# A change to a kernel

A Trainium2 kernel in raw Bass. Each change is traced through the code before it is run; then its result is given, and at the end why.

## The inputs

The reference program's inputs, by name, type and shape:

~~~text
dense_ctx: float32 [1024, 16]
ids: int32 [1024, 39]
tbl_0: float32 [12500, 16]
tbl_1: float32 [125000, 16]
tbl_2: float32 [1250, 16]
tbl_3: float32 [1250, 16]
tbl_4: float32 [12500, 16]
tbl_5: float32 [1000, 16]
tbl_6: float32 [1250, 16]
tbl_7: float32 [12500, 16]
tbl_8: float32 [12500, 16]
tbl_9: float32 [125000, 16]
tbl_10: float32 [1250, 16]
tbl_11: float32 [12500, 16]
tbl_12: float32 [12500, 16]
tbl_13: float32 [125000, 16]
tbl_14: float32 [12500, 16]
tbl_15: float32 [1250, 16]
tbl_16: float32 [1250, 16]
tbl_17: float32 [1250, 16]
tbl_18: float32 [1000, 16]
tbl_19: float32 [1250, 16]
tbl_20: float32 [12500, 16]
tbl_21: float32 [12500, 16]
tbl_22: float32 [125000, 16]
tbl_23: float32 [125000, 16]
tbl_24: float32 [125000, 16]
tbl_25: float32 [1250, 16]
tbl_26: float32 [125000, 16]
tbl_27: float32 [125000, 16]
tbl_28: float32 [125000, 16]
tbl_29: float32 [1250, 16]
tbl_30: float32 [1250, 16]
tbl_31: float32 [1000, 16]
tbl_32: float32 [1250, 16]
tbl_33: float32 [125000, 16]
tbl_34: float32 [12500, 16]
tbl_35: float32 [1000, 16]
tbl_36: float32 [1250, 16]
tbl_37: float32 [12500, 16]
tbl_38: float32 [125000, 16]
W_top1: float32 [272, 512]
b_top1: float32 [512]
W_top2: float32 [512, 256]
b_top2: float32 [256]
W_top3: float32 [256, 1]
L0_rec_W0: float32 [1521, 128]
L0_rec_W1: float32 [4992, 128]
~~~

## The kernel

This version passes the check below.

~~~python
import concourse.bass as bass
from concourse import mybir
from contextlib import ExitStack
BATCH, FIELDS, DIM, CIN = 1024, 39, 16, 128
DENSE, HID1, HID2 = 16, 512, 256
P = 128
PAIR = 2
PAIRS = BATCH // (P * PAIR)
COLS = 512
CHUNK_B = COLS // DIM
TILE_CHUNKS = P // CHUNK_B
CHUNKS = PAIR * TILE_CHUNKS
PAIR_B = PAIR * P
BLOCKS = COLS // P
BLOCK_B = P // DIM
GW = FIELDS + 1
SPLIT = 3
SR = SPLIT * FIELDS
SHIFTS = [(0, 17, 12), (6, 5, 38), (7, 35, 28), (14, 22, 14), (10, 16, 28)]
PRODUCTS = [(0, 1), (0, 2), (1, 2), (0, 3), (1, 3), (1, 4), (2, 4)]
REPS, PRODS = len(SHIFTS), len(PRODUCTS)
KEPT = 3
STEPS = [(1, 0, 1, 0), (2, 0, 2, 1), (3, 0, 2, 3), (4, 1, 2, 5)]
NSTEP = len(STEPS)
STEP_OF = [s for s, (_, _, n, _) in enumerate(STEPS) for _ in range(n)]
PREP, TAIL = 2, 1 + HID1 // P + HID2 // P + 1
def build(nc, ids, tables, sel, ident, block_mask, w0a, w0b, w1, dense_t, wt1, b1, wt2, b2, wt3, out):
    fp32, bf16, i32 = mybir.dt.float32, mybir.dt.bfloat16, mybir.dt.int32
    ALU, ACT = mybir.AluOpType, mybir.ActivationFunctionType
    M1, M2 = HID1 // P, HID2 // P
    ctx = ExitStack()
    with ctx:
        def sb(name, shape, dt=fp32):
            return ctx.enter_context(nc.sbuf_tensor(name, shape, dt))
        def pb(name, shape, dt=fp32):
            return ctx.enter_context(nc.psum_tensor(name, shape, dt))
        def sem(name):
            return ctx.enter_context(nc.semaphore(name))
        ids_all = sb("ids_all", [P, PAIR * PAIRS, FIELDS], i32)
        ids_tile = sb("ids_tile", [P, PAIR, FIELDS], i32)
        emb = sb("emb", [P, PAIR, FIELDS, DIM])
        rest = sb("rest", [P, DIM, FIELDS])
        parts = sb("parts", [P, PAIR, DIM, SPLIT, FIELDS], bf16)
        parts_t = sb("parts_t", [SR, PAIR, P, DIM], bf16)
        kept = sb("kept", [SR, 2, KEPT, COLS])
        prod = sb("prod", [SR, 2, PRODS, COLS])
        x1 = sb("x1", [P, 2, COLS])
        x1_t = sb("x1_t", [P, 2, BLOCKS, CIN])
        emb_diag = sb("emb_diag", [P, 2, BLOCKS, BLOCK_B, GW])
        gram = sb("gram", [P, GW, PAIR_B])
        z12 = sb("z12", [P, 2, PAIR_B])
        dense_sb = sb("dense_sb", [DENSE, PAIR_B])
        h1 = sb("h1", [P, M1, PAIR_B])
        h2 = sb("h2", [P, M2, PAIR_B])
        y_sb = sb("y_sb", [1, PAIR_B])
        sel_f = sb("sel_f", [SR, REPS, SR])
        sel_b = sb("sel_b", [SR, REPS, SR], bf16)
        id_f = sb("id_f", [P, P])
        id_b = sb("id_b", [P, P], bf16)
        mask = sb("mask", [P, BLOCK_B])
        w0 = sb("w0", [SR, PRODS, CIN])
        w0_b = sb("w0_b", [SR, PRODS, CIN])
        w1_sb = sb("w1_sb", [P, FIELDS, CIN])
        wt1_z = sb("wt1_z", [P, 2, HID1])
        wt1_d = sb("wt1_d", [DENSE, HID1])
        b1_sb = sb("b1_sb", [P, M1])
        wt2_sb = sb("wt2_sb", [P, M1, HID2])
        b2_sb = sb("b2_sb", [P, M2])
        wt3_sb = sb("wt3_sb", [P, M2])
        rep_ps = [pb(f"rep_ps{i}", [P, COLS]) for i in range(2)]
        x1_ps = pb("x1_ps", [P, COLS])
        x1_t_ps = pb("x1_t_ps", [P, BLOCKS, CIN])
        emb_t_ps = pb("emb_t_ps", [P, BLOCKS, P])
        gram_ps = [pb(f"gram_ps{i}", [P, COLS]) for i in range(2)]
        misc_ps = pb("misc_ps", [P, 2, PAIR_B])
        parts_ps = misc_ps[:, :, :].rearrange("p a b -> p (a b)").bitcast(bf16)\
            .rearrange("p (d b) -> p d b", b=P)
        HALF_D = DIM // PREP
        ids_loaded, sel_loaded, id_loaded, mask_loaded = (sem(n) for n in (
            "ids_loaded", "sel_loaded", "id_loaded", "mask_loaded"))
        w0_loaded, w1_loaded, top_loaded = sem("w0_loaded"), sem("w1_loaded"), sem("top_loaded")
        dense_loaded, y_stored = sem("dense_loaded"), sem("y_stored")
        ids_copied = sem("ids_copied")
        gathering = sem("gathering")
        gathered = [sem(f"gathered{h}") for h in range(PAIR)]
        sel_ready, w0_ready = sem("sel_ready"), sem("w0_ready")
        diag_ones = sem("diag_ones")
        split_steps = sem("split_steps")
        parts_turned = sem("parts_turned")
        parts_t_ready = sem("parts_t_ready")
        rep_ready = sem("rep_ready")
        rep_copied = sem("rep_copied")
        multiplied = sem("multiplied")
        x1_ready, x1_copied = sem("x1_ready"), sem("x1_copied")
        x1_turned, emb_turned = sem("x1_turned"), sem("emb_turned")
        x1_t_copied, diag_ready = sem("x1_t_copied"), sem("diag_ready")
        gram_ready, gram_copied = sem("gram_ready"), sem("gram_copied")
        tail_ready, tail_copied = sem("tail_ready"), sem("tail_copied")
        block = ctx.enter_context(nc.Block())
        @block.sync
        def _(sp):
            sp.dma_start(ids_all[:, :, :], ids.rearrange("(t p) f -> p t f", p=P)).then_inc(ids_loaded, 16)
            sp.dma_start(id_f[:, :], ident).then_inc(id_loaded, 16)
            sp.dma_start(sel_f[:, :, :], sel).then_inc(sel_loaded, 16)
            sp.dma_start(w0[:, :, :], w0a).then_inc(w0_loaded, 16)
            sp.dma_start(w0_b[:, :, :], w0b).then_inc(w0_loaded, 16)
            sp.dma_start(mask[:, :], block_mask).then_inc(mask_loaded, 16)
            sp.dma_start(w1_sb[:, :, :], w1.rearrange("(m n) o -> n m o", n=CIN)).then_inc(w1_loaded, 16)
            sp.dma_start(wt1_z[:, :, :],
                         wt1[0:2 * P, :].rearrange("(k p) n -> p k n", p=P)).then_inc(top_loaded, 16)
            sp.dma_start(wt1_d[:, :], wt1[2 * P:2 * P + DENSE, :]).then_inc(top_loaded, 16)
            sp.dma_start(wt2_sb[:, :, :], wt2.rearrange("(k p) n -> p k n", p=P)).then_inc(top_loaded, 16)
            sp.dma_start(b1_sb[:, :], b1).then_inc(top_loaded, 16)
            sp.dma_start(b2_sb[:, :], b2).then_inc(top_loaded, 16)
            sp.dma_start(wt3_sb[:, :], wt3).then_inc(top_loaded, 16)
            sp.dma_start(dense_sb[:, :], dense_t[:, 0:PAIR_B]).then_inc(dense_loaded, 16)
            def store(p, pair_slice):
                sp.wait_ge(tail_copied, TAIL * p)
                sp.dma_start(out[pair_slice, :].rearrange("b a -> a b"), y_sb[:, :]).then_inc(y_stored, 16)
                sp.wait_ge(y_stored, 16 * p)
            with sp.Fori(1, PAIRS) as p:
                store(p, bass.ds((p - 1) * PAIR_B, PAIR_B))
                sp.dma_start(dense_sb[:, :], dense_t[:, bass.ds(p * PAIR_B, PAIR_B)]).then_inc(dense_loaded, 16)
            sp.wait_ge(tail_copied, TAIL * PAIRS)
            sp.dma_start(out[(PAIRS - 1) * PAIR_B:, :].rearrange("b a -> a b"), y_sb[:, :]).then_inc(y_stored, 16)
            sp.wait_ge(y_stored, 16 * PAIRS)
        @block.gpsimd
        def _(pool):
            pool.wait_ge(ids_loaded, 16)
            def gather(p, h, first):
                if not first:
                    pool.wait_ge(gathered[h], 16 * FIELDS * p)
                src = ids_all[:, h, :] if first else ids_all[:, bass.ds(p * PAIR + h, 1), :]\
                    .rearrange("p a f -> p (a f)")
                nc.gpsimd.tensor_copy(ids_tile[:, h, :], src).then_inc(ids_copied, 1)
                pool.wait_ge(ids_copied, p * PAIR + h + 1)
                if not first:
                    pool.wait_ge(split_steps, 4 * (p * PAIR - PAIR + h + 1))
                pool.sem_inc(gathering, 1)
                for f in range(FIELDS):
                    pool.indirect_dma_start(emb[:, h, f, :], None, tables[f],
                                            bass.IndirectOffsetOnAxis(ap=ids_tile[:, h, f:f + 1], axis=0)
                                            ).then_inc(gathered[h], 16)
            for h in range(PAIR):
                gather(0, h, True)
            with pool.Fori(1, PAIRS) as p:
                for h in range(PAIR):
                    gather(p, h, False)
        @block.vector
        def _(dve):
            def split(p, h, first):
                base = 4 * (p * PAIR + h)
                dve.wait_ge(gathered[h], 16 * FIELDS * (p + 1))
                if not first:
                    dve.wait_ge(parts_t_ready, PREP * (p * PAIR - PAIR + h + 1))
                e = emb[:, h, :, :].rearrange("p f d -> p d f")
                nc.vector.tensor_copy(parts[:, h, :, 0, :], e).then_inc(split_steps, 1)
                dve.wait_ge(split_steps, base + 1)
                nc.vector.tensor_tensor(rest[:, :, :], e, parts[:, h, :, 0, :], ALU.subtract).then_inc(split_steps, 1)
                dve.wait_ge(split_steps, base + 2)
                nc.vector.tensor_copy(parts[:, h, :, 1, :], rest[:, :, :]).then_inc(split_steps, 1)
                dve.wait_ge(split_steps, base + 3)
                nc.vector.tensor_tensor(parts[:, h, :, 2, :], rest[:, :, :], parts[:, h, :, 1, :],
                                        ALU.subtract).then_inc(split_steps, 1)
            def multiply(k, c, s, reuse):
                r, a, n, i = STEPS[s]
                dve.wait_ge(rep_ready, k * REPS + r + 1)
                dve.wait_ge(rep_copied, k * KEPT + min(r + 1, KEPT))
                if s == 0 and reuse:
                    dve.wait_ge(x1_ready, k - 1)
                o, x = prod[:, c % 2, i:i + n, :], kept[:, c % 2, a:a + n, :]
                y = rep_ps[(c * REPS + r) % 2][0:SR, None, :].broadcast_to([SR, n, COLS])
                nc.vector.tensor_tensor(o, x, y, ALU.mult).then_inc(multiplied, 1)
            def diagonal(k, c, reuse):
                dve.wait_ge(emb_turned, k + 1)
                if reuse:
                    dve.wait_ge(gram_ready, (k - 1) * BLOCKS)
                e = emb_t_ps[:, :, None, 0:FIELDS].broadcast_to([P, BLOCKS, BLOCK_B, FIELDS])
                m = mask[:, None, :, None].broadcast_to([P, BLOCKS, BLOCK_B, FIELDS])
                nc.vector.tensor_tensor(emb_diag[:, c % 2, :, :, 0:FIELDS], e, m, ALU.mult).then_inc(diag_ready, 1)
            def step(p, c, first, last):
                k, more = p * CHUNKS + c, not (last and c == CHUNKS - 1)
                for s in range(NSTEP):
                    if more:
                        multiply(k + 1, c + 1, s, not (first and c == 0))
                    if s == 1:
                        diagonal(k, c, not (first and c <= 1))
                if c == 1:
                    split(p, 1, first)
                if c == 1 + TILE_CHUNKS and not last:
                    split(p + 1, 0, False)
            dve.wait_ge(sel_loaded, 16)
            nc.vector.tensor_copy(sel_b[:, :, :], sel_f[:, :, :]).then_inc(sel_ready, 1)
            dve.wait_ge(id_loaded, 16)
            nc.vector.tensor_copy(id_b[:, :], id_f[:, :]).then_inc(sel_ready, 1)
            dve.wait_ge(mask_loaded, 16)
            for c in range(2):
                nc.vector.tensor_copy(emb_diag[:, c, :, :, FIELDS],
                                      mask[:, None, :].broadcast_to([P, BLOCKS, BLOCK_B])).then_inc(diag_ones, 1)
            dve.wait_ge(w0_loaded, 32)
            nc.vector.tensor_tensor(w0[:, :, :], w0[:, :, :], w0_b[:, :, :], ALU.add).then_inc(w0_ready, 1)
            split(0, 0, True)
            for s in range(NSTEP):
                multiply(0, 0, s, False)
            for c in range(CHUNKS):
                step(0, c, True, False)
            with dve.Fori(1, PAIRS - 1) as p:
                for c in range(CHUNKS):
                    step(p, c, False, False)
            for c in range(CHUNKS):
                step(PAIRS - 1, c, False, True)
        @block.scalar
        def _(act):
            def copy_rep(k, c, r, reuse):
                act.wait_ge(rep_ready, k * REPS + r + 1)
                if reuse and r == 0:
                    act.wait_ge(multiplied, (k - 1) * NSTEP)
                    act.wait_ge(emb_turned, k - 1)
                nc.scalar.copy(kept[:, c % 2, r, :], rep_ps[(c * REPS + r) % 2][0:SR, :]).then_inc(rep_copied, 1)
            def copy_x1(k, c, reuse):
                act.wait_ge(x1_ready, k + 1)
                if reuse:
                    act.wait_ge(x1_turned, k - 1)
                nc.scalar.copy(x1[:, c % 2, :], x1_ps[:, :]).then_inc(x1_copied, 1)
            def copy_x1_t(k, c, reuse):
                act.wait_ge(x1_turned, k + 1)
                if reuse:
                    act.wait_ge(gram_ready, (k - 1) * BLOCKS)
                nc.scalar.copy(x1_t[:, c % 2, :, :], x1_t_ps[:, :, :]).then_inc(x1_t_copied, 1)
            def copy_gram(k, c, q):
                act.wait_ge(gram_ready, k * BLOCKS + q + 1)
                b0 = (c % CHUNKS) * CHUNK_B + q * BLOCK_B
                nc.scalar.copy(gram[:, :, b0:b0 + BLOCK_B],
                               gram_ps[q % 2][:, 0:BLOCK_B * GW].rearrange("p (b m) -> p m b", m=GW)
                               ).then_inc(gram_copied, 1)
            def prep(tile, h, g):
                act.wait_ge(parts_turned, tile * PREP + g + 1)
                nc.scalar.copy(parts_t[:, h, :, g * HALF_D:(g + 1) * HALF_D],
                               parts_ps[0:SR, :, :].rearrange("p d b -> p b d")).then_inc(parts_t_ready, 1)
            def cin2(q):
                act.wait_ge(tail_ready, q * TAIL + 1)
                nc.scalar.copy(z12[:, 0, :], gram[:, FIELDS, :])
                nc.scalar.copy(z12[:, 1, :], misc_ps[:, 0, :]).then_inc(tail_copied, 1)
            def relu(q, dst, bias, n, at):
                for m in range(n):
                    act.wait_ge(tail_ready, q * TAIL + at + m + 1)
                    nc.scalar.activation(dst[:, m, :], misc_ps[:, 0, :], ACT.Relu,
                                         bias=bias[:, m:m + 1]).then_inc(tail_copied, 1)
            def result(q):
                act.wait_ge(tail_ready, (q + 1) * TAIL)
                act.wait_ge(dense_loaded, 16 * (q + 1))
                nc.scalar.copy(y_sb[0:1, :], misc_ps[0:1, 0, :]).then_inc(tail_copied, 1)
            def step(p, c, first, last):
                k, more, back = p * CHUNKS + c, not (last and c == CHUNKS - 1), not (first and c == 0)
                if more:
                    for r in range(KEPT):
                        copy_rep(k + 1, c + 1, r, not (first and c == 0))
                if back:
                    copy_x1_t(k - 1, c + 1, not (first and c <= 2))
                if not first and c == 1:
                    cin2(p - 1)
                if c == 2:
                    for g in range(PREP):
                        prep(p * PAIR + 1, 1, g)
                if not first and c == 3:
                    relu(p - 1, h1, b1_sb, M1, 1)
                if not first and c == 4:
                    relu(p - 1, h2, b2_sb, M2, 1 + M1)
                if not first and c == 5:
                    result(p - 1)
                if not last and c == 6:
                    for g in range(PREP):
                        prep(p * PAIR + 2, 0, g)
                if not first and c == 1:
                    act.wait_ge(tail_copied, (p - 1) * TAIL + 1)
                if back:
                    for q in range(2):
                        copy_gram(k - 1, c + CHUNKS - 1, q)
                copy_x1(k, c, not (first and c <= 1))
                if back:
                    for q in range(2, BLOCKS):
                        copy_gram(k - 1, c + CHUNKS - 1, q)
            act.wait_ge(top_loaded, 6 * 16)
            for g in range(PREP):
                prep(0, 0, g)
            for r in range(KEPT):
                copy_rep(0, 0, r, False)
            for c in range(CHUNKS):
                step(0, c, True, False)
            with act.Fori(1, PAIRS - 1) as p:
                for c in range(CHUNKS):
                    step(p, c, False, False)
            for c in range(CHUNKS):
                step(PAIRS - 1, c, False, True)
            copy_x1_t(PAIRS * CHUNKS - 1, CHUNKS - 1, True)
            for q in range(BLOCKS):
                copy_gram(PAIRS * CHUNKS - 1, CHUNKS - 1, q)
            cin2(PAIRS - 1)
            relu(PAIRS - 1, h1, b1_sb, M1, 1)
            relu(PAIRS - 1, h2, b2_sb, M2, 1 + M1)
            result(PAIRS - 1)
        @block.tensor
        def _(pe):
            def replicate(k, c, r, reuse):
                if r >= 2:
                    pe.wait_ge(rep_copied, k * KEPT + r - 1)
                    if r > 2:
                        pe.wait_ge(multiplied, k * NSTEP + r - 2)
                elif reuse:
                    pe.wait_ge(multiplied, (k - 1) * NSTEP + r + 3)
                b0 = (c % TILE_CHUNKS) * CHUNK_B
                rhs = parts_t[:, (c // TILE_CHUNKS) % PAIR, b0:b0 + CHUNK_B, :].rearrange("p b d -> p (b d)")
                nc.tensor.matmul(rep_ps[(c * REPS + r) % 2][0:SR, :], sel_b[:, r, :], rhs,
                                 start=True, stop=True).then_inc(rep_ready, 1)
            def cin1(k, c, i, reuse):
                if i == 0 and reuse:
                    pe.wait_ge(x1_copied, k)
                if i == 0 or STEP_OF[i] != STEP_OF[i - 1]:
                    pe.wait_ge(multiplied, k * NSTEP + STEP_OF[i] + 1)
                mm = nc.tensor.matmul(x1_ps[:, :], w0[:, i, :], prod[:, c % 2, i, :],
                                      start=(i == 0), stop=(i == PRODS - 1))
                if i == PRODS - 1:
                    mm.then_inc(x1_ready, 1)
            def turn_x1(k, c, reuse):
                pe.wait_ge(x1_copied, k + 1)
                if reuse:
                    pe.wait_ge(x1_t_copied, k)
                for q in range(BLOCKS):
                    mm = nc.tensor.transpose(x1_t_ps[:, q, :], x1[:, c % 2, q * P:(q + 1) * P], id_f[:, :])
                mm.then_inc(x1_turned, 1)
            def turn_emb(k, c, reuse):
                pe.wait_ge(id_loaded, 16)
                pe.wait_ge(rep_copied, k * KEPT + 1)
                if reuse:
                    pe.wait_ge(diag_ready, k)
                for q in range(BLOCKS):
                    mm = nc.tensor.transpose(emb_t_ps[:, q, 0:SR], kept[:, c % 2, 0, q * P:(q + 1) * P],
                                             id_f[0:SR, 0:SR])
                mm.then_inc(emb_turned, 1)
            def gram_block(k, c, q, reuse):
                if q == 0:
                    pe.wait_ge(x1_t_copied, k + 1)
                    pe.wait_ge(diag_ready, k + 1)
                if reuse or q >= 2:
                    pe.wait_ge(gram_copied, k * BLOCKS + q - 1)
                nc.tensor.matmul(gram_ps[q % 2][:, 0:BLOCK_B * GW], x1_t[:, c % 2, q, :],
                                 emb_diag[:, c % 2, q, :, :].rearrange("p b m -> p (b m)"),
                                 start=True, stop=True).then_inc(gram_ready, 1)
            def prep(tile, h, g, after_tail):
                if g == 0:
                    pe.wait_ge(split_steps, 4 * (tile + 1))
                    if after_tail is not None:
                        pe.wait_ge(tail_copied, after_tail)
                else:
                    pe.wait_ge(parts_t_ready, tile * PREP + g)
                for d in range(HALF_D):
                    mm = nc.tensor.transpose(parts_ps[0:SR, d, :],
                                             parts[:, h, g * HALF_D + d, :, :].rearrange("p s f -> p (s f)"), id_b[:, :])
                mm.then_inc(parts_turned, 1)
            def cin2(q):
                pe.wait_ge(gram_copied, (q + 1) * (CHUNKS * BLOCKS))
                for m in range(FIELDS):
                    mm = nc.tensor.matmul(misc_ps[:, 0, :], w1_sb[:, m, :], gram[:, m, :],
                                          start=(m == 0), stop=(m == FIELDS - 1))
                mm.then_inc(tail_ready, 1)
            def top1(q, blocks):
                pe.wait_ge(dense_loaded, 16 * (q + 1))
                for m in blocks:
                    pe.wait_ge(tail_copied, q * TAIL + 1 + m)
                    o, cols = misc_ps[:, 0, :], slice(m * P, (m + 1) * P)
                    nc.tensor.matmul(o, wt1_z[:, 0, cols], z12[:, 0, :], start=True, stop=False)
                    nc.tensor.matmul(o, wt1_z[:, 1, cols], z12[:, 1, :], start=False, stop=False)
                    nc.tensor.matmul(o, wt1_d[:, cols], dense_sb[:, :], start=False, stop=True).then_inc(tail_ready, 1)
            def top2(q, blocks):
                for m in blocks:
                    pe.wait_ge(tail_copied, q * TAIL + 1 + M1 + m)
                    for j in range(M1):
                        mm = nc.tensor.matmul(misc_ps[:, 0, :], wt2_sb[:, j, m * P:(m + 1) * P], h1[:, j, :],
                                              start=(j == 0), stop=(j == M1 - 1))
                    mm.then_inc(tail_ready, 1)
            def top3(q):
                pe.wait_ge(tail_copied, q * TAIL + 1 + M1 + M2)
                for j in range(M2):
                    mm = nc.tensor.matmul(misc_ps[0:1, 0, :], wt3_sb[:, j:j + 1], h2[:, j, :],
                                          start=(j == 0), stop=(j == M2 - 1))
                mm.then_inc(tail_ready, 1)
            def step(p, c, first, last):
                k, more, back = p * CHUNKS + c, not (last and c == CHUNKS - 1), not (first and c == 0)
                for i in range(PRODS):
                    cin1(k, c, i, back)
                    if more and i < REPS:
                        if (c + 1) % TILE_CHUNKS == 0 and i == 0:
                            pe.wait_ge(parts_t_ready, PREP * (p * PAIR + (c + 1) // TILE_CHUNKS + 1))
                        replicate(k + 1, c + 1, i, True)
                    if i == 0:
                        turn_emb(k, c, back)
                    if i == 2 and back:
                        turn_x1(k - 1, c + 1, not (first and c == 1))
                    if i == 3 and c == 1 and not first:
                        pe.wait_ge(parts_t_ready, PREP * (p * PAIR + 1))
                        cin2(p - 1)
                    if i == 1 and c == 3 and not first:
                        pe.wait_ge(parts_t_ready, PREP * (p * PAIR + 2))
                    if 1 <= i <= M1 and c == 3 and not first:
                        top1(p - 1, [i - 1])
                    if i in (2, 4) and c == 4 and not first:
                        top2(p - 1, [i // 2 - 1])
                    if i == 3 and c == 5 and not first:
                        top3(p - 1)
                    if i in (3, 5) and c == 2:
                        prep(p * PAIR + 1, 1, (i - 3) // 2, None if first else (p - 1) * TAIL + 1)
                    if i in (3, 5) and c == 6 and not last:
                        prep(p * PAIR + 2, 0, (i - 3) // 2, None if first else p * TAIL)
                    if i >= PRODS - 2 and back:
                        for q in range(2 * (i - PRODS + 2), 2 * (i - PRODS + 2) + 2):
                            gram_block(k - 1, c + 1, q, not (first and c == 1))
            pe.wait_ge(sel_ready, 2)
            for g in range(PREP):
                prep(0, 0, g, None)
            pe.wait_ge(parts_t_ready, PREP)
            for r in range(REPS):
                replicate(0, 0, r, False)
            pe.wait_ge(w0_ready, 1)
            pe.wait_ge(diag_ones, 2)
            pe.wait_ge(w1_loaded, 16)
            pe.wait_ge(top_loaded, 6 * 16)
            for c in range(CHUNKS):
                step(0, c, True, False)
            with pe.Fori(1, PAIRS - 1) as p:
                for c in range(CHUNKS):
                    step(p, c, False, False)
            for c in range(CHUNKS):
                step(PAIRS - 1, c, False, True)
            k = PAIRS * CHUNKS - 1
            turn_x1(k, CHUNKS - 1, True)
            for q in range(BLOCKS):
                gram_block(k, CHUNKS - 1, q, True)
            pe.wait_ge(tail_copied, (PAIRS - 1) * TAIL)
            cin2(PAIRS - 1)
            top1(PAIRS - 1, range(M1))
            top2(PAIRS - 1, range(M2))
            top3(PAIRS - 1)
def product_layout(np):
    none = FIELDS * FIELDS
    ab = np.full((SR, PRODS), none)
    ba = np.full((SR, PRODS), none)
    seen = set()
    for i, (r, s) in enumerate(PRODUCTS):
        for j in range(3):
            for m in range(FIELDS):
                a, b = (m + SHIFTS[r][j]) % FIELDS, (m + SHIFTS[s][j]) % FIELDS
                if (min(a, b), max(a, b)) in seen:
                    continue
                seen.add((min(a, b), max(a, b)))
                ab[j * FIELDS + m, i] = a * FIELDS + b
                if a != b:
                    ba[j * FIELDS + m, i] = b * FIELDS + a
    assert len(seen) == FIELDS * (FIELDS + 1) // 2
    return ab, ba
def kernel(**inputs):
    import numpy as np
    import concourse.bacc as bacc
    from concourse.bass_utils import run_bass_kernel_spmd
    nc = bacc.Bacc("TRN2", target_bir_lowering=False, num_devices=1)
    sel = np.zeros((SR, REPS, SR), np.float32)
    for r, shifts in enumerate(SHIFTS):
        for j in range(3):
            for m in range(FIELDS):
                for part in range(SPLIT):
                    sel[part * FIELDS + (m + shifts[j]) % FIELDS, r, j * FIELDS + m] = 1.0
    ident = np.eye(P, dtype=np.float32)
    block_mask = np.zeros((P, BLOCK_B), np.float32)
    for b in range(BLOCK_B):
        block_mask[b * DIM:(b + 1) * DIM, b] = 1.0
    w0 = np.concatenate([inputs["L0_rec_W0"], np.zeros((1, CIN), np.float32)])
    ab, ba = product_layout(np)
    arrays = {
        "ids": np.ascontiguousarray(inputs["ids"]),
        **{f"tbl_{f}": np.ascontiguousarray(inputs[f"tbl_{f}"]) for f in range(FIELDS)},
        "sel": sel, "ident": ident, "block_mask": block_mask,
        "w0a": w0[ab], "w0b": w0[ba],
        "w1": np.ascontiguousarray(inputs["L0_rec_W1"]),
        "dense_t": np.ascontiguousarray(inputs["dense_ctx"].T),
        "wt1": np.ascontiguousarray(inputs["W_top1"]),
        "b1": np.ascontiguousarray(inputs["b_top1"].reshape(-1, P).T),
        "wt2": np.ascontiguousarray(inputs["W_top2"]),
        "b2": np.ascontiguousarray(inputs["b_top2"].reshape(-1, P).T),
        "wt3": np.ascontiguousarray(inputs["W_top3"].reshape(-1, P).T),
    }
    ap = {n: nc.dram_tensor(n, a.shape, mybir.dt.from_np(a.dtype), kind="ExternalInput").ap()
          for n, a in arrays.items()}
    out = nc.dram_tensor("y", (BATCH, 1), mybir.dt.float32, kind="ExternalOutput").ap()
    build(nc, ap["ids"], [ap[f"tbl_{f}"] for f in range(FIELDS)], ap["sel"], ap["ident"], ap["block_mask"],
          ap["w0a"], ap["w0b"], ap["w1"], ap["dense_t"], ap["wt1"], ap["b1"], ap["wt2"], ap["b2"], ap["wt3"], out)
    return run_bass_kernel_spmd(nc, [arrays], core_ids=[0]).results[0]["y"]
~~~

## The check

Each version is built for the chip and then run in the instruction-level simulator with its race detector on. The run must end, and the outputs must be finite and agree with the reference within bounds. A version can fail by a data race, a semaphore race, a deadlock, NaN or inf, wrong values, a read of memory that it has not written, or a refusal by the build. The simulator fills memory that was never written with NaN and refuses most reads of bytes that still belong to an earlier tile.

## Change 1, to the kernel above

~~~diff
--- before.py
+++ after.py
@@ -20,12 +20,11 @@
 PRODUCTS = [(0, 1), (0, 2), (1, 2), (0, 3), (1, 3), (1, 4), (2, 4)]
 REPS, PRODS = len(SHIFTS), len(PRODUCTS)
 KEPT = 3
-STEPS = [(1, 0, 1, 0), (2, 0, 2, 1), (3, 0, 2, 3), (4, 1, 2, 5)]
-NSTEP = len(STEPS)
-STEP_OF = [s for s, (_, _, n, _) in enumerate(STEPS) for _ in range(n)]
+USED_BY = [sum(s <= r for _, s in PRODUCTS) for r in range(REPS)]
+ORDER = ["P0", "P1", "L0", "L1", "P2", "P3", "L2", "L3", "P4", "P5", "L4", "P6", "L5", "L6"]
 PREP, TAIL = 2, 1 + HID1 // P + HID2 // P + 1
 def build(nc, ids, tables, sel, ident, block_mask, w0a, w0b, w1, dense_t, wt1, b1, wt2, b2, wt3, out):
-    fp32, bf16, i32 = mybir.dt.float32, mybir.dt.bfloat16, mybir.dt.int32
+    fp32, fp32r, bf16, i32 = mybir.dt.float32, mybir.dt.float32r, mybir.dt.bfloat16, mybir.dt.int32
     ALU, ACT = mybir.AluOpType, mybir.ActivationFunctionType
     M1, M2 = HID1 // P, HID2 // P
     ctx = ExitStack()
@@ -43,23 +42,27 @@
         parts = sb("parts", [P, PAIR, DIM, SPLIT, FIELDS], bf16)
         parts_t = sb("parts_t", [SR, PAIR, P, DIM], bf16)
         kept = sb("kept", [SR, 2, KEPT, COLS])
-        prod = sb("prod", [SR, 2, PRODS, COLS])
+        prod_hi = sb("prod_hi", [SR, 2, PRODS, COLS], fp32r)
+        prod_lo = sb("prod_lo", [SR, 2, PRODS, COLS], fp32r)
         x1 = sb("x1", [P, 2, COLS])
         x1_t = sb("x1_t", [P, 2, BLOCKS, CIN])
         emb_diag = sb("emb_diag", [P, 2, BLOCKS, BLOCK_B, GW])
         gram = sb("gram", [P, GW, PAIR_B])
         z12 = sb("z12", [P, 2, PAIR_B])
+        staging = gram[0:SR, :, :].rearrange("p m b -> p (m b)")
+        w0 = staging[:, 0:PRODS * CIN].rearrange("p (i o) -> p i o", o=CIN)
+        w0_b = staging[:, PRODS * CIN:2 * PRODS * CIN].rearrange("p (i o) -> p i o", o=CIN)
+        sel_f = staging[:, 2 * PRODS * CIN:2 * PRODS * CIN + REPS * SR].rearrange("p (r j) -> p r j", j=SR)
         dense_sb = sb("dense_sb", [DENSE, PAIR_B])
         h1 = sb("h1", [P, M1, PAIR_B])
         h2 = sb("h2", [P, M2, PAIR_B])
         y_sb = sb("y_sb", [1, PAIR_B])
-        sel_f = sb("sel_f", [SR, REPS, SR])
         sel_b = sb("sel_b", [SR, REPS, SR], bf16)
         id_f = sb("id_f", [P, P])
         id_b = sb("id_b", [P, P], bf16)
         mask = sb("mask", [P, BLOCK_B])
-        w0 = sb("w0", [SR, PRODS, CIN])
-        w0_b = sb("w0_b", [SR, PRODS, CIN])
+        w0_hi = sb("w0_hi", [SR, PRODS, CIN], fp32r)
+        w0_lo = sb("w0_lo", [SR, PRODS, CIN], fp32r)
         w1_sb = sb("w1_sb", [P, FIELDS, CIN])
         wt1_z = sb("wt1_z", [P, 2, HID1])
         wt1_d = sb("wt1_d", [DENSE, HID1])
@@ -68,12 +71,14 @@
         b2_sb = sb("b2_sb", [P, M2])
         wt3_sb = sb("wt3_sb", [P, M2])
         rep_ps = [pb(f"rep_ps{i}", [P, COLS]) for i in range(2)]
+        prod_ps = [pb(f"prod_ps{i}", [P, COLS]) for i in range(2)]
         x1_ps = pb("x1_ps", [P, COLS])
         x1_t_ps = pb("x1_t_ps", [P, BLOCKS, CIN])
-        emb_t_ps = pb("emb_t_ps", [P, BLOCKS, P])
-        gram_ps = [pb(f"gram_ps{i}", [P, COLS]) for i in range(2)]
-        misc_ps = pb("misc_ps", [P, 2, PAIR_B])
-        parts_ps = misc_ps[:, :, :].rearrange("p a b -> p (a b)").bitcast(bf16)\
+        gram_ps = pb("gram_ps", [P, COLS])
+        misc_ps = pb("misc_ps", [P, COLS])
+        emb_t_ps = misc_ps[:, 0:BLOCKS * P].rearrange("p (q r) -> p q r", r=P)
+        tail_ps = misc_ps[:, 0:PAIR_B]
+        parts_ps = misc_ps[:, :].bitcast(bf16)\
             .rearrange("p (d b) -> p d b", b=P)
         HALF_D = DIM // PREP
         ids_loaded, sel_loaded, id_loaded, mask_loaded = (sem(n) for n in (
@@ -90,7 +95,8 @@
         parts_t_ready = sem("parts_t_ready")
         rep_ready = sem("rep_ready")
         rep_copied = sem("rep_copied")
-        multiplied = sem("multiplied")
+        prod_ready = sem("prod_ready")
+        hi_ready, lo_ready = sem("hi_ready"), sem("lo_ready")
         x1_ready, x1_copied = sem("x1_ready"), sem("x1_copied")
         x1_turned, emb_turned = sem("x1_turned"), sem("emb_turned")
         x1_t_copied, diag_ready = sem("x1_t_copied"), sem("diag_ready")
@@ -162,15 +168,19 @@
                 dve.wait_ge(split_steps, base + 3)
                 nc.vector.tensor_tensor(parts[:, h, :, 2, :], rest[:, :, :], parts[:, h, :, 1, :],
                                         ALU.subtract).then_inc(split_steps, 1)
-            def multiply(k, c, s, reuse):
-                r, a, n, i = STEPS[s]
-                dve.wait_ge(rep_ready, k * REPS + r + 1)
-                dve.wait_ge(rep_copied, k * KEPT + min(r + 1, KEPT))
-                if s == 0 and reuse:
-                    dve.wait_ge(x1_ready, k - 1)
-                o, x = prod[:, c % 2, i:i + n, :], kept[:, c % 2, a:a + n, :]
-                y = rep_ps[(c * REPS + r) % 2][0:SR, None, :].broadcast_to([SR, n, COLS])
-                nc.vector.tensor_tensor(o, x, y, ALU.mult).then_inc(multiplied, 1)
+            def multiply(k, c, i, reuse):
+                a, r = PRODUCTS[i]
+                if i == 0 or PRODUCTS[i - 1][1] != r:
+                    dve.wait_ge(rep_ready, k * REPS + r + 1)
+                    dve.wait_ge(rep_copied, k * KEPT + min(r + 1, KEPT))
+                if reuse or i >= 2:
+                    dve.wait_ge(lo_ready, k * PRODS + i - 1)
+                nc.vector.tensor_tensor(prod_ps[(c + i) % 2][0:SR, :], kept[:, c % 2, a, :],
+                                        rep_ps[(c * REPS + r) % 2][0:SR, :], ALU.mult).then_inc(prod_ready, 1)
+            def low_part(k, c, i):
+                dve.wait_ge(hi_ready, k * PRODS + i + 1)
+                nc.vector.tensor_tensor(prod_lo[:, c % 2, i, :], prod_ps[(c + i) % 2][0:SR, :],
+                                        prod_hi[:, c % 2, i, :].bitcast(fp32), ALU.subtract).then_inc(lo_ready, 1)
             def diagonal(k, c, reuse):
                 dve.wait_ge(emb_turned, k + 1)
                 if reuse:
@@ -178,13 +188,16 @@
                 e = emb_t_ps[:, :, None, 0:FIELDS].broadcast_to([P, BLOCKS, BLOCK_B, FIELDS])
                 m = mask[:, None, :, None].broadcast_to([P, BLOCKS, BLOCK_B, FIELDS])
                 nc.vector.tensor_tensor(emb_diag[:, c % 2, :, :, 0:FIELDS], e, m, ALU.mult).then_inc(diag_ready, 1)
+            def part(k, c, what, reuse):
+                if what[0] == "P":
+                    multiply(k, c, int(what[1]), reuse)
+                else:
+                    low_part(k, c, int(what[1]))
             def step(p, c, first, last):
                 k, more = p * CHUNKS + c, not (last and c == CHUNKS - 1)
-                for s in range(NSTEP):
-                    if more:
-                        multiply(k + 1, c + 1, s, not (first and c == 0))
-                    if s == 1:
-                        diagonal(k, c, not (first and c <= 1))
+                diagonal(k, c, not (first and c <= 1))
+                for what in ORDER if more else ():
+                    part(k + 1, c + 1, what, True)
                 if c == 1:
                     split(p, 1, first)
                 if c == 1 + TILE_CHUNKS and not last:
@@ -199,9 +212,14 @@
                                       mask[:, None, :].broadcast_to([P, BLOCKS, BLOCK_B])).then_inc(diag_ones, 1)
             dve.wait_ge(w0_loaded, 32)
             nc.vector.tensor_tensor(w0[:, :, :], w0[:, :, :], w0_b[:, :, :], ALU.add).then_inc(w0_ready, 1)
+            dve.wait_ge(w0_ready, 1)
+            nc.vector.tensor_copy(w0_hi[:, :, :], w0[:, :, :]).then_inc(w0_ready, 1)
+            dve.wait_ge(w0_ready, 2)
+            nc.vector.tensor_tensor(w0_lo[:, :, :], w0[:, :, :], w0_hi[:, :, :].bitcast(fp32),
+                                    ALU.subtract).then_inc(w0_ready, 1)
             split(0, 0, True)
-            for s in range(NSTEP):
-                multiply(0, 0, s, False)
+            for what in ORDER:
+                part(0, 0, what, False)
             for c in range(CHUNKS):
                 step(0, c, True, False)
             with dve.Fori(1, PAIRS - 1) as p:
@@ -214,9 +232,14 @@
             def copy_rep(k, c, r, reuse):
                 act.wait_ge(rep_ready, k * REPS + r + 1)
                 if reuse and r == 0:
-                    act.wait_ge(multiplied, (k - 1) * NSTEP)
+                    act.wait_ge(prod_ready, (k - 1) * PRODS)
                     act.wait_ge(emb_turned, k - 1)
                 nc.scalar.copy(kept[:, c % 2, r, :], rep_ps[(c * REPS + r) % 2][0:SR, :]).then_inc(rep_copied, 1)
+            def high_part(k, c, i, reuse):
+                act.wait_ge(prod_ready, k * PRODS + i + 1)
+                if i == 0 and reuse:
+                    act.wait_ge(x1_ready, k - 1)
+                nc.scalar.copy(prod_hi[:, c % 2, i, :], prod_ps[(c + i) % 2][0:SR, :]).then_inc(hi_ready, 1)
             def copy_x1(k, c, reuse):
                 act.wait_ge(x1_ready, k + 1)
                 if reuse:
@@ -231,7 +254,7 @@
                 act.wait_ge(gram_ready, k * BLOCKS + q + 1)
                 b0 = (c % CHUNKS) * CHUNK_B + q * BLOCK_B
                 nc.scalar.copy(gram[:, :, b0:b0 + BLOCK_B],
-                               gram_ps[q % 2][:, 0:BLOCK_B * GW].rearrange("p (b m) -> p m b", m=GW)
+                               gram_ps[:, 0:BLOCK_B * GW].rearrange("p (b m) -> p m b", m=GW)
                                ).then_inc(gram_copied, 1)
             def prep(tile, h, g):
                 act.wait_ge(parts_turned, tile * PREP + g + 1)
@@ -240,51 +263,58 @@
             def cin2(q):
                 act.wait_ge(tail_ready, q * TAIL + 1)
                 nc.scalar.copy(z12[:, 0, :], gram[:, FIELDS, :])
-                nc.scalar.copy(z12[:, 1, :], misc_ps[:, 0, :]).then_inc(tail_copied, 1)
-            def relu(q, dst, bias, n, at):
-                for m in range(n):
+                nc.scalar.copy(z12[:, 1, :], tail_ps).then_inc(tail_copied, 1)
+            def relu(q, dst, bias, blocks, at):
+                for m in blocks:
                     act.wait_ge(tail_ready, q * TAIL + at + m + 1)
-                    nc.scalar.activation(dst[:, m, :], misc_ps[:, 0, :], ACT.Relu,
+                    nc.scalar.activation(dst[:, m, :], tail_ps, ACT.Relu,
                                          bias=bias[:, m:m + 1]).then_inc(tail_copied, 1)
             def result(q):
                 act.wait_ge(tail_ready, (q + 1) * TAIL)
                 act.wait_ge(dense_loaded, 16 * (q + 1))
-                nc.scalar.copy(y_sb[0:1, :], misc_ps[0:1, 0, :]).then_inc(tail_copied, 1)
+                nc.scalar.copy(y_sb[0:1, :], misc_ps[0:1, 0:PAIR_B]).then_inc(tail_copied, 1)
             def step(p, c, first, last):
                 k, more, back = p * CHUNKS + c, not (last and c == CHUNKS - 1), not (first and c == 0)
+                reuse = not (first and c == 0)
+                def high(*products):
+                    for i in products if more else ():
+                        high_part(k + 1, c + 1, i, reuse)
                 if more:
                     for r in range(KEPT):
-                        copy_rep(k + 1, c + 1, r, not (first and c == 0))
+                        copy_rep(k + 1, c + 1, r, reuse)
+                high(0)
                 if back:
                     copy_x1_t(k - 1, c + 1, not (first and c <= 2))
-                if not first and c == 1:
-                    cin2(p - 1)
-                if c == 2:
-                    for g in range(PREP):
-                        prep(p * PAIR + 1, 1, g)
-                if not first and c == 3:
-                    relu(p - 1, h1, b1_sb, M1, 1)
-                if not first and c == 4:
-                    relu(p - 1, h2, b2_sb, M2, 1 + M1)
-                if not first and c == 5:
-                    result(p - 1)
-                if not last and c == 6:
-                    for g in range(PREP):
-                        prep(p * PAIR + 2, 0, g)
-                if not first and c == 1:
-                    act.wait_ge(tail_copied, (p - 1) * TAIL + 1)
+                for i in range(1, PRODS - 1):
+                    high(i)
+                    if c == 2 and i in (1, 4):
+                        prep(p * PAIR + 1, 1, i // 4)
+                    if c == 6 and i in (1, 4) and not last:
+                        prep(p * PAIR + 2, 0, i // 4)
+                    if c == 1 and i == 5 and not first:
+                        cin2(p - 1)
+                        act.wait_ge(tail_copied, (p - 1) * TAIL + 1)
+                        for q in range(BLOCKS - 1):
+                            copy_gram(k - 1, c + CHUNKS - 1, q)
+                    if c == 5 and i == 3 and not first:
+                        result(p - 1)
+                    if back and i >= 3 and (first or c != 1):
+                        copy_gram(k - 1, c + CHUNKS - 1, i - 3)
+                    if c == 3 and i >= 2 and not first:
+                        relu(p - 1, h1, b1_sb, [i - 2], 1)
+                    if c == 4 and i in (2, 4) and not first:
+                        relu(p - 1, h2, b2_sb, [i // 2 - 1], 1 + M1)
+                copy_x1(k, c, not (first and c <= 1))
+                high(PRODS - 1)
                 if back:
-                    for q in range(2):
-                        copy_gram(k - 1, c + CHUNKS - 1, q)
-                copy_x1(k, c, not (first and c <= 1))
-                if back:
-                    for q in range(2, BLOCKS):
-                        copy_gram(k - 1, c + CHUNKS - 1, q)
+                    copy_gram(k - 1, c + CHUNKS - 1, BLOCKS - 1)
             act.wait_ge(top_loaded, 6 * 16)
             for g in range(PREP):
                 prep(0, 0, g)
             for r in range(KEPT):
                 copy_rep(0, 0, r, False)
+            for i in range(PRODS):
+                high_part(0, 0, i, False)
             for c in range(CHUNKS):
                 step(0, c, True, False)
             with act.Fori(1, PAIRS - 1) as p:
@@ -296,8 +326,8 @@
             for q in range(BLOCKS):
                 copy_gram(PAIRS * CHUNKS - 1, CHUNKS - 1, q)
             cin2(PAIRS - 1)
-            relu(PAIRS - 1, h1, b1_sb, M1, 1)
-            relu(PAIRS - 1, h2, b2_sb, M2, 1 + M1)
+            relu(PAIRS - 1, h1, b1_sb, range(M1), 1)
+            relu(PAIRS - 1, h2, b2_sb, range(M2), 1 + M1)
             result(PAIRS - 1)
         @block.tensor
         def _(pe):
@@ -305,9 +335,9 @@
                 if r >= 2:
                     pe.wait_ge(rep_copied, k * KEPT + r - 1)
                     if r > 2:
-                        pe.wait_ge(multiplied, k * NSTEP + r - 2)
+                        pe.wait_ge(prod_ready, k * PRODS + USED_BY[r - 2])
                 elif reuse:
-                    pe.wait_ge(multiplied, (k - 1) * NSTEP + r + 3)
+                    pe.wait_ge(prod_ready, (k - 1) * PRODS + USED_BY[r + 3])
                 b0 = (c % TILE_CHUNKS) * CHUNK_B
                 rhs = parts_t[:, (c // TILE_CHUNKS) % PAIR, b0:b0 + CHUNK_B, :].rearrange("p b d -> p (b d)")
                 nc.tensor.matmul(rep_ps[(c * REPS + r) % 2][0:SR, :], sel_b[:, r, :], rhs,
@@ -315,10 +345,11 @@
             def cin1(k, c, i, reuse):
                 if i == 0 and reuse:
                     pe.wait_ge(x1_copied, k)
-                if i == 0 or STEP_OF[i] != STEP_OF[i - 1]:
-                    pe.wait_ge(multiplied, k * NSTEP + STEP_OF[i] + 1)
-                mm = nc.tensor.matmul(x1_ps[:, :], w0[:, i, :], prod[:, c % 2, i, :],
-                                      start=(i == 0), stop=(i == PRODS - 1))
+                pe.wait_ge(lo_ready, k * PRODS + i + 1)
+                hi, lo = prod_hi[:, c % 2, i, :], prod_lo[:, c % 2, i, :]
+                nc.tensor.matmul(x1_ps[:, :], w0_hi[:, i, :], hi, start=(i == 0), stop=False)
+                nc.tensor.matmul(x1_ps[:, :], w0_hi[:, i, :], lo, start=False, stop=False)
+                mm = nc.tensor.matmul(x1_ps[:, :], w0_lo[:, i, :], hi, start=False, stop=(i == PRODS - 1))
                 if i == PRODS - 1:
                     mm.then_inc(x1_ready, 1)
             def turn_x1(k, c, reuse):
@@ -341,16 +372,14 @@
                 if q == 0:
                     pe.wait_ge(x1_t_copied, k + 1)
                     pe.wait_ge(diag_ready, k + 1)
-                if reuse or q >= 2:
-                    pe.wait_ge(gram_copied, k * BLOCKS + q - 1)
-                nc.tensor.matmul(gram_ps[q % 2][:, 0:BLOCK_B * GW], x1_t[:, c % 2, q, :],
+                if reuse or q >= 1:
+                    pe.wait_ge(gram_copied, k * BLOCKS + q)
+                nc.tensor.matmul(gram_ps[:, 0:BLOCK_B * GW], x1_t[:, c % 2, q, :],
                                  emb_diag[:, c % 2, q, :, :].rearrange("p b m -> p (b m)"),
                                  start=True, stop=True).then_inc(gram_ready, 1)
-            def prep(tile, h, g, after_tail):
+            def prep(tile, h, g):
                 if g == 0:
                     pe.wait_ge(split_steps, 4 * (tile + 1))
-                    if after_tail is not None:
-                        pe.wait_ge(tail_copied, after_tail)
                 else:
                     pe.wait_ge(parts_t_ready, tile * PREP + g)
                 for d in range(HALF_D):
@@ -360,14 +389,14 @@
             def cin2(q):
                 pe.wait_ge(gram_copied, (q + 1) * (CHUNKS * BLOCKS))
                 for m in range(FIELDS):
-                    mm = nc.tensor.matmul(misc_ps[:, 0, :], w1_sb[:, m, :], gram[:, m, :],
+                    mm = nc.tensor.matmul(tail_ps, w1_sb[:, m, :], gram[:, m, :],
                                           start=(m == 0), stop=(m == FIELDS - 1))
                 mm.then_inc(tail_ready, 1)
             def top1(q, blocks):
                 pe.wait_ge(dense_loaded, 16 * (q + 1))
                 for m in blocks:
                     pe.wait_ge(tail_copied, q * TAIL + 1 + m)
-                    o, cols = misc_ps[:, 0, :], slice(m * P, (m + 1) * P)
+                    o, cols = tail_ps, slice(m * P, (m + 1) * P)
                     nc.tensor.matmul(o, wt1_z[:, 0, cols], z12[:, 0, :], start=True, stop=False)
                     nc.tensor.matmul(o, wt1_z[:, 1, cols], z12[:, 1, :], start=False, stop=False)
                     nc.tensor.matmul(o, wt1_d[:, cols], dense_sb[:, :], start=False, stop=True).then_inc(tail_ready, 1)
@@ -375,13 +404,13 @@
                 for m in blocks:
                     pe.wait_ge(tail_copied, q * TAIL + 1 + M1 + m)
                     for j in range(M1):
-                        mm = nc.tensor.matmul(misc_ps[:, 0, :], wt2_sb[:, j, m * P:(m + 1) * P], h1[:, j, :],
+                        mm = nc.tensor.matmul(tail_ps, wt2_sb[:, j, m * P:(m + 1) * P], h1[:, j, :],
                                               start=(j == 0), stop=(j == M1 - 1))
                     mm.then_inc(tail_ready, 1)
             def top3(q):
                 pe.wait_ge(tail_copied, q * TAIL + 1 + M1 + M2)
                 for j in range(M2):
-                    mm = nc.tensor.matmul(misc_ps[0:1, 0, :], wt3_sb[:, j:j + 1], h2[:, j, :],
+                    mm = nc.tensor.matmul(misc_ps[0:1, 0:PAIR_B], wt3_sb[:, j:j + 1], h2[:, j, :],
                                           start=(j == 0), stop=(j == M2 - 1))
                 mm.then_inc(tail_ready, 1)
             def step(p, c, first, last):
@@ -393,34 +422,38 @@
                             pe.wait_ge(parts_t_ready, PREP * (p * PAIR + (c + 1) // TILE_CHUNKS + 1))
                         replicate(k + 1, c + 1, i, True)
                     if i == 0:
+                        if c == 3:
+                            pe.wait_ge(parts_t_ready, PREP * (p * PAIR + 2))
+                        elif c == 7 and not last:
+                            pe.wait_ge(parts_t_ready, PREP * (p * PAIR + 3))
+                        elif not first and c in (2, 4, 5, 6):
+                            pe.wait_ge(tail_copied, (p - 1) * TAIL + {2: 1, 4: 1 + M1, 5: 1 + M1 + M2, 6: TAIL}[c])
                         turn_emb(k, c, back)
                     if i == 2 and back:
                         turn_x1(k - 1, c + 1, not (first and c == 1))
+                    if i == 1 and (c == 2 or (c in (1, 3, 4, 5) and not first) or (c == 6 and not last)):
+                        pe.wait_ge(diag_ready, k + 1)
                     if i == 3 and c == 1 and not first:
-                        pe.wait_ge(parts_t_ready, PREP * (p * PAIR + 1))
                         cin2(p - 1)
-                    if i == 1 and c == 3 and not first:
-                        pe.wait_ge(parts_t_ready, PREP * (p * PAIR + 2))
-                    if 1 <= i <= M1 and c == 3 and not first:
-                        top1(p - 1, [i - 1])
-                    if i in (2, 4) and c == 4 and not first:
-                        top2(p - 1, [i // 2 - 1])
+                    if 3 <= i < 3 + M1 and c == 3 and not first:
+                        top1(p - 1, [i - 3])
+                    if i in (3, 5) and c == 4 and not first:
+                        top2(p - 1, [(i - 3) // 2])
                     if i == 3 and c == 5 and not first:
                         top3(p - 1)
-                    if i in (3, 5) and c == 2:
-                        prep(p * PAIR + 1, 1, (i - 3) // 2, None if first else (p - 1) * TAIL + 1)
-                    if i in (3, 5) and c == 6 and not last:
-                        prep(p * PAIR + 2, 0, (i - 3) // 2, None if first else p * TAIL)
-                    if i >= PRODS - 2 and back:
-                        for q in range(2 * (i - PRODS + 2), 2 * (i - PRODS + 2) + 2):
-                            gram_block(k - 1, c + 1, q, not (first and c == 1))
+                    if i in (2, 5) and c == 2:
+                        prep(p * PAIR + 1, 1, (i - 2) // 3)
+                    if i in (2, 5) and c == 6 and not last:
+                        prep(p * PAIR + 2, 0, (i - 2) // 3)
+                    if i >= PRODS - BLOCKS and back:
+                        gram_block(k - 1, c + 1, i - PRODS + BLOCKS, not (first and c == 1))
             pe.wait_ge(sel_ready, 2)
             for g in range(PREP):
-                prep(0, 0, g, None)
+                prep(0, 0, g)
             pe.wait_ge(parts_t_ready, PREP)
             for r in range(REPS):
                 replicate(0, 0, r, False)
-            pe.wait_ge(w0_ready, 1)
+            pe.wait_ge(w0_ready, 3)
             pe.wait_ge(diag_ones, 2)
             pe.wait_ge(w1_loaded, 16)
             pe.wait_ge(top_loaded, 6 * 16)
~~~

### Trace

1. The hunks in order.
   - Constants: `STEPS` goes; `USED_BY` and `ORDER` come in, with fp32r.
   - SBUF: `prod` becomes fp32r `prod_hi`/`prod_lo`. `w0`, `w0_b`, `sel_f` become views of `gram`. `w0_hi`/`w0_lo` are new.
   - PSUM: two `prod_ps` banks are new, `gram_ps` shrinks to one, and `emb_t_ps`, `tail_ps`, `parts_ps` all alias `misc_ps`.
   - Semaphores: `multiplied` becomes `prod_ready`, `hi_ready`, `lo_ready`.
   - Vector: one product per instruction, `low_part`, diagonal first, weight split.
   - Scalar: `high_part`, with copies and tail work spread over i.
   - Tensor: three matmuls per product, new waits around `misc_ps`, one gram block per i.

2. Space. PSUM: rep 2, prod 2, x1, x1_t, gram, misc give 8 banks of 8. SBUF growth: `prod_hi`+`prod_lo` 57,344 against `prod` 28,672; w0 pairs equal at 7,168; `sel_f` frees 2,340. Summed over all tensors the total is about 203,370 bytes per partition against about 212,800, a margin above 9 KiB.

3. Does the staging overlay get overwritten early? It spans 1,792 + 585 = 2,377 of 10,240 words, three disjoint pieces. The first `copy_gram` follows `gram_ready`; the tensor queue passed `sel_ready` 2 and `w0_ready` 3 before that. The last reader of staging is `w0_lo`, whose increment makes `w0_ready` 3. The in-place add, `w0_hi` and `w0_lo` are chained by waits at 1 and 2. `cin2` reads `gram` only after 32 copies, so every column has been rewritten.

4. Operand legality. `multiply` reads `kept` (SBUF) and `rep_ps` (PSUM), writing fp32 PSUM. `low_part` reads `prod_ps` and `prod_hi` in SBUF. The Trainium skill allows at most one PSUM tensor input for a vector instruction; both comply. Both matmul operands are fp32r, written as fp32r by a copy or a subtract. Output is 512 fp32 columns, one bank. Numerically hi·hi + hi·lo + lo·hi drops only lo·lo. The Trainium skill does not say how fp32r rounds; subtracting `prod_hi` bitcast to fp32 captures whatever rounding happened at the write.

5. `prod_ps[(c + i) % 2]`. Product i of chunk k replaces i−2; i=0 replaces product 5 of chunk k−1 (parity (c−1+5) = c). The wait `lo_ready >= k*7 + i - 1` covers exactly L(i−2), or L5 when i=0 and L6 when i=1. L waits on `hi_ready`, so the scalar read is finished too. `ORDER` puts L3 before P5 and L4 before P6, so no wait looks ahead.

6. `prod_hi`/`prod_lo` reuse. Scalar waits `x1_ready >= k-1` at i=0, covering chunk k−2, the previous user of that half. `prod_lo` is written after `hi_ready`, hence after that same wait. At k=0 and 1 both halves are fresh.

7. `rep_ps`. `USED_BY` = [0, 1, 3, 5, 7]. r=3 replaces r=1: P0 done and copy 1 done. r=4 replaces r=2: three products and copy 2. r=0 of the next chunk replaces r=3: five products; r=1 replaces r=4: seven. r=2 replaces r=0: copied, and never a vector PSUM operand. The parity (c*5+r)%2 holds with c=8 for c=0. The `rep_copied` wait keeps the vector read of a bank after the scalar copy of it.

8. `misc_ps`: is each user finished before the next? Pair p=1:
   - c=1: turn_emb, `diag_ready` k+1 at i=1, then `cin2(0)`.
   - c=2: turn_emb waits `tail_copied` 1, diag wait, prep at i=2 and 5.
   - c=3: waits `parts_t_ready` 2·(2+2)=8, then turn_emb, diag wait, top1 at 3..6.
   - c=4 waits 5, c=5 waits 7, c=6 waits 8; each then has the diag wait before other use.
   - c=7 waits `parts_t_ready` 10, after the c=6 prep.
   - c=0 and 1: turn_emb follows only turn_emb, and its `diag_ready` k wait covers the previous diagonal.

   In p=0 only the preps matter, and c=2, 6 have the diag wait. In the last pair c=6 has no prep. The closing `cin2(3)` follows `gram_block(31)`, which waited `diag_ready` 32. Within a tail stage, each block waits for the preceding `tail_copied`.

9. `gram_ps` single: block q waits `gram_copied >= k*4 + q`, all earlier blocks; only block 0 of chunk 0 skips it. `copy_gram` at c=1 follows `tail_copied >= (p-1)*8 + 1`, so `gram` columns are not overwritten while `cin2` or the z12 copy reads them.

10. Could the reordered queues deadlock? A middle step: scalar runs copies 0..2, high 0, copy_x1_t, high i, copy_gram i−3 for i=3..5, copy_x1, high 6, copy_gram 3. Tensor runs turn_x1 at i=2 and gram blocks 0..3 at i=3..6. High 3 needs P3, thus replicate 3, issued before gram 0. Gram 1 at i=4 needs copy 0; replicate 4 precedes it and needs only P2. Copy_x1 needs cin1 6, issued before gram 3. High 6 needs P6, after L4. It advances.

11. Vector starts step k with diagonal(k). Tensor reaches turn_emb(k) after replicate 0, which needs P4 of chunk k from the preceding vector step. The diag wait at i=1 needs L6 of chunk k, thus high 6 in scalar step k−1, which depends on nothing later in tensor step k.

12. Special steps.
    - c=1: scalar does high up to 5, then cin2, then copies 0..2. Tensor issues cin2 and gram 0 at i=3, then replicate 4 before gram 1 blocks; P5 follows, so scalar gets there.
    - c=2: scalar prep 0 after high 1 meets tensor prep at i=2, after turn_x1. Prep 1 after high 4 meets tensor i=5, issued before gram 2; gram 1 needs copy 0 only.
    - c=3: relu 0 after high 2 meets top1 at i=3; relu m meets i=3+m, and copy_gram m precedes relu m+1.
    - c=4: relu 0 at scalar i=2 meets tensor i=3, relu 1 meets i=5.
    - c=5: top3 precedes gram 0, as result precedes copy 0.

13. Counts. Tail: 1+4+2+1 = 8 per pair. `copy_gram` at c=1 is 3+1 = 4, elsewhere 3+1. The last step has no `more`: highs and products are skipped on scalar, vector and tensor alike. `parts_t` halves are rewritten at c=2 and c=6, after their replicates (ending at c=6 of the previous pair and c=2) on the tensor queue, which completes matmuls in program order.

14. No fault was found. The riskiest access is the aliasing of `emb_t_ps`, the tail and `parts_ps` in one bank; `pe.wait_ge(diag_ready, k + 1)` together with the per-c waits before `turn_emb` closes it. What remains open is the builder's treatment of fp32r. The forecast is a pass.

Verdict before the run: it passes the check (chance of passing: 85 in 100).

### Result

The version passed the check.

## Why change 1 passed

A near version deadlocked:

~~~text
DeadlockException: Deadlock detected!
simulate(): machine quiescent with 12 timeline(s) still parked — deadlock:
  Core 0: PE waits for ACT, ACT waits for PE.
  The program has branches, so an instruction said to be still to come may never run.
  Core 0: PE is stuck at I-4330 (Matmult, kernel.py:377): gram_copied (Sem131) is 40 and must be >= 41. ACT I-2337 (TensorCopy, kernel.py:256) adds 1 on each pass of its loop, and ACT is stuck in that loop at I-2586; 67 more instructions would add to it.
[cut]
~~~

From that version to this one:

~~~diff
--- before.py
+++ after.py
@@ -297,12 +297,12 @@
                         for q in range(BLOCKS - 1):
                             copy_gram(k - 1, c + CHUNKS - 1, q)
-                    if c == 3 and i <= M1 and not first:
-                        relu(p - 1, h1, b1_sb, [i - 1], 1)
-                    if c == 4 and i in (2, 4) and not first:
-                        relu(p - 1, h2, b2_sb, [i // 2 - 1], 1 + M1)
                     if c == 5 and i == 3 and not first:
                         result(p - 1)
                     if back and i >= 3 and (first or c != 1):
                         copy_gram(k - 1, c + CHUNKS - 1, i - 3)
+                    if c == 3 and i >= 2 and not first:
+                        relu(p - 1, h1, b1_sb, [i - 2], 1)
+                    if c == 4 and i in (2, 4) and not first:
+                        relu(p - 1, h2, b2_sb, [i // 2 - 1], 1 + M1)
                 copy_x1(k, c, not (first and c <= 1))
                 high(PRODS - 1)
~~~

The easiest place to break is the scalar queue's order in step c == 3. `gram_ps` is now a single bank, so block 1 waits `pe.wait_ge(gram_copied, k * BLOCKS + q)`: block 0 must already be copied. The tensor queue issues `top1` block 0 then gram 0 at i = 3, block 1 then gram 1 at i = 4, and block 2 at i = 5.

The near version ran `relu(p - 1, h1, b1_sb, [i - 1], 1)` for i = 1 to 4, above `copy_gram`. At i = 3, relu 2 therefore came before copy 0. Relu 2 needs `top1` block 2, which stands behind gram 1, and gram 1 needs copy 0.

The message fits: `gram_copied` is 40 and must reach 41, which is 10 * 4 + 1, block 1 of chunk 10, issued at p = 1, c = 3. The message does not say what I-2586 waits for; likely it is relu 2's `tail_ready`.

The version here puts `copy_gram(k - 1, c + CHUNKS - 1, i - 3)` first and uses `[i - 2]` for i of at least 2. Copy 0 precedes relu 1 and copy 1 precedes relu 2, so every wait points at work already reachable. The deciding rule comes from the code: each queue stops at an unmet wait.

The trace in hindsight. The forecast was right. Step 12 decided it: "copy_gram m precedes relu m+1" is the order whose loss stops the near version. It recounts correctly: copies 0, 1, 2 at i = 3, 4, 5 stand ahead of relus 1, 2, 3. Step 14 named the `misc_ps` aliasing as the riskiest access, while the near version broke on the ordering that step 12 had closed. The doubt in steps 4 and 14 about fp32r is settled for the builder and the simulator only; chip behaviour is not run.

To carry over. When a PSUM buffer drops from two banks to one and its copies share an in-order queue with other stages, list both queues' issue order for each special step. Check that no stage placed before a copy needs work that the producer queues behind a wait for that copy.
